# A change to a kernel

A Trainium2 kernel in Tile for eight cores. Each change is traced through the code before it is run; then its result is given, and at the end why.

## The inputs

From the reference program:

~~~python
kernel_name = 'mk_hybrid_d1_jaxref_r8_8b4b0c'
~~~

The reference program's inputs, by name, type and shape, before any split over the cores:

~~~text
L0_attn_a_query: bfloat16 [4, 512, 256]
L0_attn_a_key: bfloat16 [2, 256, 256]
L0_attn_a_value: bfloat16 [2, 256, 256]
L0_attn_a_Wqkv: bfloat16 [768, 256]
L0_attn_a_Wproj: bfloat16 [256, 256]
L0_attn_a_bproj: bfloat16 [256]
L0_attn_b_Wq: bfloat16 [256, 2048]
L0_attn_b_Wk: bfloat16 [256, 2048]
L0_attn_b_Wv: bfloat16 [256, 2048]
L0_attn_b_Wb: bfloat16 [256, 16]
L0_attn_b_bb: bfloat16 [16]
L0_attn_b_Wg: bfloat16 [256, 2048]
L0_attn_b_Wo: bfloat16 [2048, 256]
L0_attn_b_qconv_w: bfloat16 [2048, 4]
L0_attn_b_qconv_b: bfloat16 [2048]
L0_attn_b_kconv_w: bfloat16 [2048, 4]
L0_attn_b_kconv_b: bfloat16 [2048]
L0_attn_b_qn_w: bfloat16 [128]
L0_attn_b_qn_b: bfloat16 [128]
L0_attn_b_kn_w: bfloat16 [128]
L0_attn_b_kn_b: bfloat16 [128]
L0_ffn_w1: bfloat16 [256, 256]
L0_ffn_w3: bfloat16 [256, 256]
L0_ffn_w2: bfloat16 [256, 256]
L0_ffn_wr: bfloat16 [8, 256]
~~~

## The kernel

This version passes the check below. Parts that the changes do not touch are left out, as marked.

~~~python
import numpy as np
from concourse import mybir, bass
from concourse.libnrt import PhysicalAddress, get_dma_mask_from_physical, logical_to_physical_core_id
from concourse.kernels.custom_comms.operand import DstId, remote_transfer
BF = mybir.dt.bfloat16
F32 = mybir.dt.float32
ACT = mybir.ActivationFunctionType
ALU = mybir.AluOpType
AX = mybir.AxisListType
GROUPS = [list(range(8))]
EPS = 1e-5
SAFE = 1e25
def input_shard_spec():
    return {
        "L0_attn_b_Wq": (None, "hbm"),
        "L0_attn_b_Wk": (None, "hbm"),
        "L0_attn_b_Wv": (None, "hbm"),
        "L0_attn_b_Wg": (None, "hbm"),
        "L0_attn_b_Wo": ("hbm", None),
        "L0_attn_b_Wb": (None, "hbm"),
        "L0_attn_b_bb": ("hbm",),
        "L0_attn_b_qconv_w": ("hbm", None),
# ... lines 23 to 26 left out
def p2p(cc, tc, sem, plan, waits):
    for arm in tc.SwitchCoreId([mybir.EngineType.Pool], n=512):
        r = arm.logical % 8
        base = arm.logical - r
        me = int(arm) % 128
        sends = plan(r)
        if not sends:
            cc.wait_entry_barrier(synchronizes=[])
        else:
            taken = 0
            transfers = []
            for d, src, dst, n_eng in sends:
                pd = logical_to_physical_core_id(base + d, arm.node_id_4, trn_type="TRN2")
                free = get_dma_mask_from_physical(me, pd) & ~taken
                mine = [e for e in range(16) if free >> e & 1][:n_eng]
                assert len(mine) == n_eng
                mask = sum(1 << e for e in mine)
                taken |= mask
                pa = PhysicalAddress.from_phys(pd)
                assert pa.rid == arm.pa.rid
                transfers.append(remote_transfer(
                    dst_ids=[DstId(rid=pa.rid, pnc=pa.pnc)], dma_engine_mask=mask,
                    remote_sem=sem.sem, src=src, dst=dst))
            cc.remote_dma_fused(transfers)
        w = waits(r)
        if w:
            cc.wait_inc(sem, w[0], acquire=w[1])
def kernel(tc, ins, outs):
# ... lines 55 to 57 left out
    V, S, G, T = nc.vector, nc.scalar, nc.gpsimd, nc.tensor
# ... lines 59 to 61 left out
    def const(arr, name):
        return nc.inline_tensor(np.ascontiguousarray(arr), name=name)
# ... lines 64 to 75 left out
    with es:
        cst = es.enter_context(tc.sbuf_pool(name="cst", bufs=1))
        wk = es.enter_context(tc.sbuf_pool(name="wk", bufs=2))
        esa = contextlib.ExitStack()
        pa_ = esa.enter_context(tc.sbuf_pool(name="pa", bufs=1))
        wraw = pa_.tile([96, 2, 256], BF, name="wraw")
        xall = pa_.tile([128, 8, 256], BF, name="xall")
        wqkv_d = ins["L0_attn_a_Wqkv"].rearrange("(j r) d -> j r d", j=4)
        def load_x(b, eng):
            eng.dma_start(out=xall[:, 2 * b:2 * b + 2, :],
                          in_=x[b, bass.ds(half * 256, 256), :].rearrange("(q p) d -> p q d", p=128))
# ... lines 87 to 91 left out
        ident = cst.tile([128, 128], BF, name="ident")
        G.memset(ident[:], 1.0)
        G.affine_select(out=ident[:], in_=ident[:], pattern=[[1, 128]], compare_op=ALU.is_equal, fill=0.0, base=0, channel_multiplier=-1)
        def load(name, shape, src, dt=BF, eng=None):
            t = cst.tile(shape, dt, name=name)
            (eng or nc.sync).dma_start(out=t[:], in_=src)
            return t
# ... lines 99 to 104 left out
        cw = cst.tile([128, 2, 8, 4], BF, name="cw")
        cb = cst.tile([128, 2, 8], BF, name="cb")
        for i, nm in ((0, "k"), (1, "q")):
            nc.sync.dma_start(out=cw[:, i, :, :], in_=ins[f"L0_attn_b_{nm}conv_w"].rearrange("(h p) t -> p h t", p=128))
        nv = cst.tile([128, 4], BF, name="nv")
# ... lines 110 to 124 left out
        pall1 = cst.tile([128, 8, 16], F32, name="pall1")
        pall2 = cst.tile([128, 8, 16], F32, name="pall2")
        xrows = cst.tile([8, 8, 256], F32, name="xrows")
        xT = cst.tile([128, 2, 2, 256], BF, name="xT")
        recv = cst.tile([128, 512], BF, name="recv")
        kout = [cst.tile([128, 8, 256], BF, name=f"kout{q}") for q in range(2)]
        kvo = [pa_.tile([128, 2, 392], BF, name=f"kvo{i}") for i in range(2)]
        kvp = [pa_.tile([128, 2, 392], BF, name=f"kvp{i}") for i in range(2)]
        zeros = cst.tile([128, 272], BF, name="zeros")
        V.memset(zeros[:], 0.0)
        neghalf = cst.tile([128, 16], F32, name="neghalf")
        V.memset(neghalf[:], -0.5)
        epst = cst.tile([128, 1], F32, name="epst")
        V.memset(epst[:], EPS)
        onesb = cst.tile([128, 1], BF, name="onesb")
        V.memset(onesb[:], 1.0)
        onesf = cst.tile([128, 128], F32, name="onesf")
        G.memset(onesf[:], 1.0)
        identf = cst.tile([128, 128], F32, name="identf")
# ... lines 144 to 148 left out
        qkt = [pa_.tile([128, 2, 2, 128], BF, name=f"qkt{i}") for i in range(2)]
        QM = [pa_.tile([128, 4, 256], BF, name=f"QM{b}") for b in range(4)]
# ... lines 151 to 156 left out
        def kv_tile(b, own, n):
            t = (kvo if own else kvp)[b // 2][:, b % 2, :]
            return t[:, 128 * n:128 * n + 128], t[:, 256 + 68 * n:324 + 68 * n].rearrange("p (j e) -> p j e", e=17)
# ... lines 160 to 162 left out
        ctxn = cst.tile([128, 2, 256], BF, name="ctxn")
        ctxT = cst.tile([128, 2, 256], BF, name="ctxT")
        x1 = cst.tile([128, 2, 256], F32, name="x1")
        wT = {}
        esq = contextlib.ExitStack()
        psa = esq.enter_context(tc.psum_pool(name="psa", bufs=1))
        def tb(shape, dt=F32):
            return psa.tile(list(shape), dt, name="tb", bufs=2)
        esm = contextlib.ExitStack()
        esm.enter_context(tc.manual_schedule(engines={mybir.EngineType.PE, mybir.EngineType.Activation, mybir.EngineType.DVE, mybir.EngineType.Pool}))
        rden = cst.tile([128, 4, 2, 4, 1], F32, name="rden")
        cpb = [psa.tile([128, 2, 2, 4, 17], F32, name=f"cps{i}") for i in range(2)]
        def clear(n):
            for i in range(n):
                T.matmul(cpb[i % 2][:].rearrange("p b q j e -> p (b q j e)"), zeros[:, 0:128], zeros[:], start=True, stop=False,
                         skip_group_check=True)
        clear(22)
        wmean = wk.tile([96, 2, 1], F32, name="wmean")
        wcen = pa_.tile([96, 2, 256], BF, name="wcen")
        for a in range(2):
            scr = wk.tile([96, 256], F32, name="wscr")
            S.activation(out=scr[:], in_=wraw[:, a, :], func=ACT.Copy, scale=1.0 / 256, accum_out=wmean[:, a, :])
            V.tensor_scalar(out=wcen[:, a, :], in0=wraw[:, a, :], scalar1=wmean[:, a, :], scalar2=None, op0=ALU.subtract)
        RS, XG = {}, {}
        def prep_x(b, copy, name="tb"):
            pt = psa.tile([128, 2, 2, 128], BF, name=name, bufs=2)
            for i in range(2):
                for k in range(2):
                    T.transpose(pt[:, k, i, :], xall[:, 2 * b + i, 128 * k:128 * k + 128], ident[:])
            XG[b] = wk.tile([128, 2, 256], BF, name="xg", bufs=4)
            copy(out=XG[b][:], in_=pt[:].rearrange("p k i t -> p k (i t)"))
        def prep_stats(b):
            st = wk.tile([128, 2, 6], F32, name="lna_st")
            mv = wk.tile([128, 2, 2], F32, name="lna_mv")
            rs = wk.tile([128, 2, 1], F32, name="lna_rs", bufs=4)
            for i in range(2):
                V.bn_stats(out=st[:, i, :], in_=xall[:, 2 * b + i, :])
            RS[b] = mv, rs
            def aggregate():
                for i in range(2):
                    V.bn_aggr(out=mv[:, i, :], in_=st[:, i, :])
            return aggregate
        def prep_rs(b):
            mv, rs = RS[b]
            S.activation(out=rs[:], in_=mv[:, :, 1:2], func=ACT.Ln, bias=epst[:])
            S.activation(out=rs[:], in_=rs[:], func=ACT.Exp, scale=-0.5)
        def prep_qkv(b):
# ... lines 210 to 219 left out
            V.tensor_tensor(out=vo[:, :, :, 0:16], in0=pk[:, :, 128:192].rearrange("p i (j e) -> p i j e", e=16),
                            in1=rs[:].unsqueeze(3).broadcast_to([128, 2, 4, 16]), op=ALU.mult)
        def prep_t(b, copy):
            pts = {}
            for c in (1, 0):
                pts[c] = tb((128, 2, 128), BF)
                for i in range(2):
                    T.transpose(pts[c][:, i, :], qkt[b % 2][:, i, c, :], ident[:])
            copy(out=kvo[b // 2][:, b % 2, 0:256], in_=pts[1][:].rearrange("p i t -> p (i t)"))
            for j in range(4):
                s = slice(32 * j, 32 * j + 32)
                V.tensor_copy(out=QM[b][s, j, :], in_=pts[0][s].rearrange("p i t -> p (i t)"))
        CPS = [cpb[b // 2][:, b % 2] for b in range(4)]
        PE = {}
        units = [(b, own, n) for own in (True, False) for b in range(4) for n in range(2)]
        def u_scores(u):
            b, own, n = units[u]
            ps = psa.tile([128, 4, 256], F32, name="sps", bufs=2)
            for jp in range(2):
                T.matmul(ps[:, 2 * jp:2 * jp + 2, :], kv_tile(b, own, n)[0], QM[b][:, 2 * jp:2 * jp + 2, :], start=True, stop=True)
            pe = wk.tile([128, 4, 256], BF, name="pexp", bufs=3)
            S.activation(out=pe[:], in_=ps[:], func=ACT.Exp, scale=0.25)
            PE[u] = pe
        def u_values(u):
            b, own, n = units[u]
            for j in range(4):
                for q in range(2):
                    T.matmul(CPS[b][:, q, j, :], PE[u][:, j, 128 * q:128 * q + 128], kv_tile(b, own, n)[1][:, j, :],
                             start=False, stop=(not own and n == 1), skip_group_check=True)
        def normalise(b, cps):
            V.reciprocal(out=rden[:, b], in_=cps[:, :, :, 16:17])
            V.tensor_tensor(out=ctxn[:, :, 64 * b:64 * b + 64].rearrange("p q (j e) -> p q j e", e=16), in0=cps[:, :, :, 0:16],
                            in1=rden[:, b].broadcast_to([128, 2, 4, 16]), op=ALU.mult)
        chk = cst.tile([128, 4, 2, 4, 1], F32, name="chk")
        def check(b, cps):
            V.tensor_tensor(out=chk[:, b], in0=cps[:, :, :, 16:17], in1=rden[:, b], op=ALU.max)
        def ctx_t(k, alloc):
            pt = alloc((128, 2, 128), BF)
            for q in range(2):
                T.transpose(pt[:, q, :], ctxn[:, q, 128 * k:128 * k + 128], ident[:])
            V.tensor_copy(out=ctxT[:, k, :], in_=pt[:].rearrange("p q t -> p (q t)"))
        def small_weight(nm, alloc, copy):
            pt = alloc((128, 2, 256), BF)
            for k in range(2):
                for o in range(2):
                    T.transpose(pt[:, k, 128 * o:128 * o + 128], wsmall[nm][:, o, 128 * k:128 * k + 128], ident[:])
            wT[nm] = cst.tile([128, 2, 256], BF, name=nm + "T")
            copy(out=wT[nm][:], in_=pt[:])
        def router_weight(alloc, copy):
            pt = alloc((128, 2, 8), BF)
            for k in range(2):
                T.transpose(pt[:, k, :], wr_raw[:, 128 * k:128 * k + 128], ident[:8, :8])
            copy(out=wrT[:], in_=pt[:])
        wrT = cst.tile([128, 2, 8], BF, name="wrT")
        cmat = cst.tile([128, 128], BF, name="cmat")
        gm = cst.tile([128, 4, 128], BF, name="gm")
        cbf = cst.tile([128, 2, 8], F32, name="cbf")
        diag = cst.tile([128, 16, 2, 2, 64], BF, name="diag")
        wcol = cst.tile([128, 16, 2, 2], BF, name="wcol")
        ident2 = cst.tile([128, 64], BF, name="ident2")
        def constants_b():
            nvf = cst.tile([128, 4], F32, name="nvf")
            G.tensor_copy(out=nvf[:], in_=nv[:])
            vec = cst.tile([128, 4], F32, name="vec")
            G.tensor_tensor(out=vec[:, 0:1], in0=nvf[:, 0:1], in1=nvf[:, 2:3], op=ALU.mult)
            G.tensor_tensor(out=vec[:, 1:2], in0=nvf[:, 2:3], in1=nvf[:, 1:2], op=ALU.mult)
            G.tensor_tensor(out=vec[:, 2:3], in0=nvf[:, 0:1], in1=nvf[:, 3:4], op=ALU.mult)
            pw = cst.tile([128, 128], F32, name="pw")
            G.tensor_scalar(out=pw[:], in0=projm, scalar1=vec[:, 0:1], scalar2=None, op0=ALU.mult)
            gvb = cst.tile([128, 128], F32, name="gvb")
            G.tensor_copy(out=gvb[:], in_=vec[:, 1:2].broadcast_to([128, 128]))
            bqb = cst.tile([128, 128], F32, name="bqb")
            G.tensor_copy(out=bqb[:], in_=nvf[:, 1:2].broadcast_to([128, 128]))
            def m(pcm, i):
                if i == 0:
                    T.matmul(pcm[:, 0:128], projm, pw[:], start=True, stop=True)
                elif i == 1:
                    T.matmul(pcm[:, 128:256], gvb[:], projm, start=True, stop=True)
                else:
                    T.matmul(pcm[:, 256:257], projm, vec[:, 2:3], start=True, stop=True)
                    T.matmul(pcm[:, 257:258], bqb[:], nvf[:, 3:4], start=True, stop=True)
            return nvf, m
        def constants_c(nvf, pcm):
            cms = cst.tile([128, 258], F32, name="cms")
            S.copy(out=cms[:], in_=pcm[:, 0:258])
            cadd = cst.tile([128, 2], F32, name="cadd")
            G.tensor_scalar(out=cadd[:], in0=cms[:, 256:258], scalar1=1.0 / 128, scalar2=None, op0=ALU.mult)
            G.tensor_scalar(out=cmat[:], in0=cms[:, 0:128], scalar1=cadd[:, 0:1], scalar2=None, op0=ALU.add)
            for h in range(4):
                G.tensor_scalar(out=gm[:, h, :], in0=cms[:, 128:256], scalar1=cadd[:, 1:2], scalar2=msk[:, h:h + 1],
                                op0=ALU.add, op1=ALU.mult)
        tiles = [(h, i) for h in range(8) for i in (1, 0)]
        built = [0]
        def tap_weights():
            G.tensor_tensor(out=ident2[:], in0=ident[:, 0:64], in1=ident[:, 64:128], op=ALU.add)
            for b in range(2):
                for o in range(2):
                    src, dst = slice(64 * b, 64 * b + 64), slice(64 * (b ^ o), 64 * (b ^ o) + 64)
                    G.tensor_copy(out=wcol[dst, :, b, :].rearrange("q (h i) p -> q h i p", i=2),
                                  in_=cw[src].rearrange("q i h (p o) -> q h i p o", o=2)[:, :, :, :, o])
        def diagonals(n):
            c = built[0]
            n = min(n, 16 - c)
            if n:
                V.tensor_tensor(out=diag[:, c:c + n].rearrange("q c b p k -> q (c b p) k"),
                                in0=ident2[:].unsqueeze(1).broadcast_to([128, 4 * n, 64]),
                                in1=wcol[:, c:c + n].rearrange("q c b p -> q (c b p)").unsqueeze(2).broadcast_to([128, 4 * n, 64]),
                                op=ALU.mult)
            built[0] += n
        xpb = cst.tile([128, 2, 256], F32, name="xpb")
        def send_kv(i, sem):
            p2p(cc, tc, sem,
                lambda r: [(r ^ 1, kvo[i][:].rearrange("p b c -> p (b c)"), kvp[i][:].rearrange("p b c -> p (b c)"), 8)],
                lambda r: None)
        pt = tb((128, 2, 192), BF)
        for a in range(2):
            for k in range(2):
                T.transpose(pt[:, k, 96 * a:96 * a + 96], wcen[:, a, 128 * k:128 * k + 128], ident[:96, :96])
        aggregate = prep_stats(0)
        wqkvT = pa_.tile([128, 2, 192], BF, name="wqkvT")
# ... lines 340 to 344 left out
        prep_rs(0)
        prep_x(1, S.copy, "sps")
        clear(3)
        aggregate = prep_stats(1)
# ... lines 349 to 352 left out
        prep_t(0, S.copy)
        prep_x(2, S.copy, "sps")
        prep_qkv(1)
        prep_x(3, S.copy, "sps")
        clear(3)
        u_scores(0)
# ... lines 359 to 382 left out
        cc.wait_inc(s_k1, 8, acquire=[kvp[1][:]])
        nvf, cmm = constants_b()
        u_scores(6)
        u_values(4)
        u_scores(7)
        u_values(5)
        for u in range(6, 16):
# ... lines 390 to 392 left out
            if u >= 9 and u % 2 == 1:
                normalise((u - 8) // 2, CPS[(u - 8) // 2])
                check((u - 8) // 2, CPS[(u - 8) // 2])
            if u == 7:
                small_weight("wproj", tb, V.tensor_copy)
            if u == 8:
                V.tensor_tensor(out=xpb[:], in0=xown[:], in1=bproj[:].unsqueeze(1).broadcast_to([128, 2, 256]), op=ALU.add)
            if u == 13:
                ctx_t(0, tb)
            if u == 14:
                pcm = tb((128, 260))
                for i in range(3):
                    cmm(pcm, i)
            if u in (8, 9, 10):
                small_weight(("w1", "w3", "w2")[u - 8], tb, V.tensor_copy)
            if u == 11:
                router_weight(tb, V.tensor_copy)
            if 9 <= u < 13:
                diagonals(2)
        cmax = cst.tile([128, 1], F32, name="cmax")
        V.reduce_max(out=cmax[:], in_=chk[:].rearrange("p b q j o -> p (b q j o)"), axis=AX.X)
        bad = cst.tile([128, 1], BF, name="bad")
        V.tensor_scalar(out=bad[:], in0=cmax[:], scalar1=SAFE, scalar2=None, op0=ALU.is_gt)
        ctx_t(1, tb)
        pbad = tb((1, 1))
        T.matmul(pbad[:], bad[:], onesb[:], start=True, stop=True)
        nbad = cst.tile([1, 1], mybir.dt.int32, name="nbad")
        S.copy(out=nbad[:], in_=pbad[:])
        constants_c(nvf, pcm)
        esq.close()
        esm.close()
        psb = es.enter_context(tc.psum_pool(name="psb", bufs=1))
        def bank(shape=(128, 512), dt=F32):
            return psb.tile(list(shape), dt, name="bk", bufs=8)
        es.enter_context(tc.manual_schedule(engines={mybir.EngineType.PE, mybir.EngineType.Activation, mybir.EngineType.DVE}))
        x1q = [x1[:, q, :] for q in range(2)]
        def project_a(q):
            po = bank((128, 256))
            for k in range(2):
                T.matmul(po[:], ctxT[:, k, 128 * q:128 * q + 128], wT["wproj"][:, k, :], start=k == 0, stop=k == 1)
            V.tensor_tensor(out=x1[:, q, :], in0=po[:], in1=xpb[:, q, :], op=ALU.add)
        def ln_t(xt, dst, make):
            xnb = [wk.tile([128, 256], BF, name=f"ffx{q}") for q in range(2)]
            st = [wk.tile([128, 6], F32, name=f"ln_st{q}") for q in range(2)]
            mv = [wk.tile([128, 2], F32, name=f"ln_mv{q}") for q in range(2)]
            rs = [wk.tile([128, 1], F32, name=f"ln_rs{q}") for q in range(2)]
            def power(q):
                S.activation(out=rs[q][:], in_=mv[q][:, 1:2], func=ACT.Ln, bias=epst[:])
                S.activation(out=rs[q][:], in_=rs[q][:], func=ACT.Exp, scale=-0.5)
            make(0)
            V.bn_stats(out=st[0][:], in_=xt[:, 0, :])
            make(1)
            V.bn_aggr(out=mv[0][:], in_=st[0][:])
            power(0)
            V.bn_stats(out=st[1][:], in_=xt[:, 1, :])
            V.bn_aggr(out=mv[1][:], in_=st[1][:])
            power(1)
            for q in range(2):
                V.tensor_scalar(out=xnb[q][:], in0=xt[:, q, :], scalar1=mv[q][:, 0:1], scalar2=rs[q][:],
                                op0=ALU.subtract, op1=ALU.mult)
            for q in range(2):
                pt = bank((128, 2, 128), BF)
                for k in range(2):
                    T.transpose(pt[:, k, :], xnb[q][:, 128 * k:128 * k + 128], ident[:])
                V.tensor_copy(out=dst[:, :, 128 * q:128 * q + 128], in_=pt[:])
        xnT1 = cst.tile([128, 2, 256], BF, name="xnT1")
        ln_t(x1, xnT1, project_a)
        unsafe = nc.values_load(nbad[0:1, 0:1], min_val=0, max_val=128)
        with tc.If(unsafe > 0):
            cflat = ctxn[:].rearrange("p q c -> p (q c)")
            with tc.For_i(0, 8, 1) as i:
                for b in range(4):
                    ps = bank()
                    for own in (True, False):
                        t = (kvo if own else kvp)[b // 2][:, b % 2, 0:256]
                        T.matmul(ps[:, 0 if own else 256:256 if own else 512],
                                 QM[b][:].rearrange("p j t -> p (j t)")[:, bass.ds(i * 128, 128)], t, start=True, stop=True)
                    neg = wk.tile([128, 1], F32, name="gneg")
                    V.reduce_max(out=neg[:], in_=ps[:], axis=AX.X)
                    V.tensor_scalar(out=neg[:], in0=neg[:], scalar1=-0.25, scalar2=None, op0=ALU.mult)
                    pr = wk.tile([128, 4, 128], BF, name="gprob")
                    S.activation(out=pr[:].rearrange("p n k -> p (n k)"), in_=ps[:], func=ACT.Exp, scale=0.25, bias=neg[:])
                    pt = bank((128, 4, 128), BF)
                    for n in range(4):
                        T.transpose(pt[:, n, :], pr[:, n, :], ident[:])
                    prT = wk.tile([128, 4, 128], BF, name="gprobT")
                    V.tensor_copy(out=prT[:], in_=pt[:])
                    pc = bank((128, 17))
                    for n in range(4):
                        kv = (kvo if n < 2 else kvp)[b // 2][:, b % 2, :]
                        T.matmul(pc[:], prT[:, n, :], kv[:, bass.ds((i // 2) * 17 + (256 + 68 * (n % 2)), 17)], start=n == 0, stop=n == 3)
                    rd = wk.tile([128, 1], F32, name="grd")
                    V.reciprocal(out=rd[:], in_=pc[:, 16:17])
                    V.tensor_scalar(out=cflat[:, bass.ds((i % 2) * 256 + (i // 2) * 16 + 64 * b, 16)], in0=pc[:, 0:16],
                                    scalar1=rd[:], scalar2=None, op0=ALU.mult)
            for k in range(2):
                ctx_t(k, bank)
            ln_t(x1, xnT1, project_a)
        esa.close()
        pb = es.enter_context(tc.sbuf_pool(name="pb", bufs=1, reuse_waits="tile"))
        kx = pb.tile([128, 8, 512], BF, name="ks")
        qx = pb.tile([128, 8, 512], BF, name="qs")
        gx = pb.tile([128, 8, 512], BF, name="gs")
        vx = pb.tile([128, 4, 1024], BF, name="vs")
        ya = [pb.tile([128, 4, 128], BF, name=f"ya{g}") for g in range(2)]
        rowt = [pb.tile([128, 4, 4], F32, name=f"rowt{g}") for g in range(2)]
        ra = [pb.tile([128, 512], BF, name=f"ra{g}") for g in range(2)]
        rb = [pb.tile([4, 512], F32, name=f"rb{g}") for g in range(2)]
        kb = [pb.tile([128, 512], BF, name=f"kb{i}") for i in range(8)]
        rowb = [pb.tile([128, 512], F32, name=f"rowb{i}") for i in range(6)]
        AHEAD = 6
        pre = [pb.tile([128, 2, 2, 516], BF, name=f"pre{i}") for i in range(4)]
        for t in ya:
            G.memset(t[:], 0.0)
        for t in pre:
            G.memset(t[:, :, :, 0:4], 0.0)
        S.preload_act_table_set("silu_and_others")
        def ffn(xnT, fill=(lambda: None,) * 3):
            ph = [bank((128, 2, 128)) for q in range(2)]
            pl = bank((128, 2, 8))
            h1 = [wk.tile([128, 2, 128], BF, name=f"h1{q}") for q in range(2)]
            h2 = [wk.tile([128, 256], BF, name=f"h2{q}") for q in range(2)]
            for q in range(2):
                for o in range(2):
                    for k in range(2):
                        T.matmul(ph[q][:, o, :], wT["w1"][:, k, 128 * o:128 * o + 128], xnT[:, k, 128 * q:128 * q + 128],
                                 start=k == 0, stop=k == 1)
                for k in range(2):
                    T.matmul(pl[:, q, :], xnT[:, k, 128 * q:128 * q + 128], wrT[:, k, :], start=k == 0, stop=k == 1)
                S.activation(out=h1[q][:], in_=ph[q][:], func=ACT.Silu)
            fill[0]()
            m8 = wk.tile([128, 2, 8], F32, name="m8")
            for q in range(2):
                V.max(out=m8[:, q, :], in_=pl[:, q, :])
            dl = wk.tile([128, 2, 1], F32, name="dl")
            V.tensor_tensor(out=dl[:], in0=m8[:, :, 0:1], in1=m8[:, :, 1:2], op=ALU.subtract)
            th = wk.tile([128, 2, 1], F32, name="th")
            S.activation(out=th[:], in_=dl[:], func=ACT.Tanh, scale=0.5)
            eq = wk.tile([128, 2, 2, 8], F32, name="eq")
            for k in range(2):
                V.tensor_tensor(out=eq[:, k], in0=pl[:], in1=m8[:, :, k:k + 1].broadcast_to([128, 2, 8]), op=ALU.is_equal)
            es_ = wk.tile([128, 2, 8], F32, name="eqs")
            V.tensor_tensor(out=es_[:], in0=eq[:, 0], in1=eq[:, 1], op=ALU.add)
            ed = wk.tile([128, 2, 8], F32, name="eqd")
            V.tensor_tensor(out=ed[:], in0=eq[:, 0], in1=eq[:, 1], op=ALU.subtract)
            V.tensor_tensor(out=ed[:], in0=ed[:], in1=th[:].broadcast_to([128, 2, 8]), op=ALU.mult)
            gt = wk.tile([128, 2, 8], BF, name="gt")
            V.tensor_tensor(out=gt[:], in0=ed[:], in1=es_[:], op=ALU.add)
            for q in range(2):
                ph2 = bank((128, 256))
                for k in range(2):
                    T.matmul(ph2[:], h1[q][:, k, :], wT["w3"][:, k, :], start=k == 0, stop=k == 1)
                S.activation(out=h2[q][:], in_=ph2[:], func=ACT.Silu)
            fill[1]()
            part = wk.tile([128, 2, 8], F32, name="fpart")
            pp = bank((128, 2, 8))
            for o in range(2):
                for q in range(2):
                    T.matmul(pp[:, o, :], h2[q][:, 128 * o:128 * o + 128], gt[:, q, :], start=q == 0, stop=q == 1)
            fill[2]()
            V.tensor_scalar(out=part[:], in0=pp[:], scalar1=0.5, scalar2=None, op0=ALU.mult)
            return part
        def ffn_rows(pall):
            totb = wk.tile([128, 2, 8], BF, name="totb")
            with nc.allow_low_precision(reason="the sum is rounded once, as an operand of the next product"):
                V.reduce_sum(out=totb[:].rearrange("p o e -> p (o e)"), in_=pall[:].rearrange("p r c -> p c r"), axis=AX.X)
            py = bank((8, 256))
            for k in range(2):
                T.matmul(py[:], totb[:, k, :], wT["w2"][:, k, :], start=k == 0, stop=k == 1)
            return py
        def xmov(k):
            return xT[:, :, k, :]
        def gate(h):
            pg = bank()
            for k in range(2):
                T.matmul(pg[:], bw["Wg"][:, k, 128 * h:128 * h + 128], xmov(k), start=k == 0, stop=k == 1)
            S.activation(out=gx[:, h, :], in_=pg[:], func=ACT.Silu)
        def vproj(n, c, copy):
            pv = bank()
            for k in range(2):
                T.matmul(pv[:], xT[:, n // 2, k, 128 * (n % 2):128 * (n % 2) + 128],
                         bw["Wv"][:, k, 512 * c:512 * c + 512], start=k == 0, stop=k == 1)
            copy(out=vx[:, n, 512 * c:512 * c + 512], in_=pv[:])
        dsts = {1: kx, 0: qx}
        wnm = {1: "Wk", 0: "Wq"}
        sqs = {}
        def stage_p(c):
            h, i = tiles[c]
            pp = bank()
            for k in range(2):
                T.matmul(pp[:], bw[wnm[i]][:, k, 128 * h:128 * h + 128], xmov(k), start=k == 0, stop=k == 1)
            for b in range(2):
                s = slice(64 * b, 64 * b + 64)
                on_act = c % 2 == 0 if c < AHEAD else c % 4 == 0
                (S.copy if on_act else V.tensor_copy)(out=pre[h % 4][s, c % 2, b, 4:516], in_=pp[s, :])
            if c % 2:
                for b in range(2):
                    s, d = slice(64 * b, 64 * b + 64), slice(64 - 64 * b, 128 - 64 * b)
                    nc.sync.dma_start(out=pre[h % 4][d, :, b, 3:515], in_=pre[h % 4][s, :, b, 4:516])
        xflat = xnT1[:].rearrange("p k t -> p (k t)")
        p2p(cc, tc, s_xt,
            lambda r: [(r, xflat, xT[:, r % 2, :, :].rearrange("p k t -> p (k t)"), 8),
                       (r ^ 1, xflat, xT[:, r % 2, :, :].rearrange("p k t -> p (k t)"), 8)],
            lambda r: None)
        cc.remote_dma_broadcast_einops(xrows[:], x1[0:8, 0, :], remote_sem=s_xr, repeat="R p f -> S p R f")
        cc.wait_inc(s_xt, 16, acquire=[xT[:]])
        def fill_a():
            diagonals(2)
        def fill_b():
            for h in range(2):
                gate(h)
            diagonals(2)
        def fill_c():
            for h in range(2, 5):
                gate(h)
        part1 = ffn(xnT1, (fill_a, fill_b, fill_c))
        cc.remote_dma_broadcast_einops(pall1[:], part1[:].rearrange("p o e -> p (o e)"), remote_sem=s_p1, repeat="R p f -> S p R f")
        cc.wait_inc(s_xr, 16, acquire=[xrows[:]])
# ... lines 611 to 613 left out
        py = ffn_rows(pall1)
        x2r = wk.tile([8, 1, 256], F32, name="x2r")
        V.tensor_tensor(out=x2r[:, 0, :], in0=py[:], in1=xrows[:, 0, :], op=ALU.add)
        yfl = wk.tile([8, 256], F32, name="yfl")
        xr = wk.tile([8, 256], BF, name="xr")
        str_ = wk.tile([8, 6], F32, name="lnr_st")
        mvr = wk.tile([8, 2], F32, name="lnr_mv")
        rsr = wk.tile([8, 1], F32, name="lnr_rs")
        V.bn_stats(out=str_[:], in_=x2r[:, 0, :])
        V.bn_aggr(out=mvr[:], in_=str_[:])
        V.tensor_scalar(out=rsr[:], in0=mvr[:, 1:2], scalar1=EPS, scalar2=None, op0=ALU.add)
        G.tensor_tensor(out=rsr[:], in0=rsr[:], in1=neghalf[:8, 0:1], op=ALU.pow)
        V.tensor_scalar(out=xr[:], in0=x2r[:, 0, :], scalar1=mvr[:, 0:1], scalar2=rsr[:], op0=ALU.subtract, op1=ALU.mult)
        for h in range(5, 8):
            gate(h)
        for c in range(1, 3):
            stage_p(c)
        pt = bank((128, 2, 8), BF)
        for k in range(2):
            T.transpose(pt[:, k, :], xr[:, 128 * k:128 * k + 128], ident[:8, :8])
        dlt = wk.tile([128, 2, 8], F32, name="dlt")
        V.tensor_tensor(out=dlt[:], in0=pt[:], in1=xT[:, 0, :, 0:8], op=ALU.subtract)
        xfix = wk.tile([128, 2, 8], BF, name="xfix")
        for k in range(2):
            V.scalar_tensor_tensor(out=xfix[:, k, :], in0=dlt[:, k, :], scalar=flags[:, 1:2], in1=xT[:, 0, k, 0:8],
                                   op0=ALU.mult, op1=ALU.add)
        for c in range(3, AHEAD):
            stage_p(c)
        V.tensor_copy(out=xT[:, 0, :, 0:8], in_=xfix[:])
        pfx = bank((128, AHEAD, 8))
        for c in range(AHEAD):
            h, i = tiles[c]
# ... lines 646 to 652 left out
        for n in (1, 2):
            for c in range(2):
                vproj(n, c, S.copy if c else V.tensor_copy)
        pgf = bank((128, 8, 8))
        for h in range(8):
            for k in range(2):
                T.matmul(pgf[:, h, :], bw["Wg"][:, k, 128 * h:128 * h + 128], xfix[:, k, :], start=k == 0, stop=k == 1)
        S.activation(out=gx[:, :, 0:8], in_=pgf[:], func=ACT.Silu)
        pz = bank((128, 4, 8))
        for n in range(4):
            for k in range(2):
                T.matmul(pz[:, n, :], xT[:, n // 2, k, 128 * (n % 2):128 * (n % 2) + 128], wb[:, k, :], start=k == 0, stop=k == 1)
        stat = psb.tile([128, 2, 4, 4, 2, 2], F32, name="bk", bufs=8)
        def stage_c(c):
            h, i = tiles[c]
            assert built[0] > c
            pc = bank()
            for p in range(2):
                for b in range(2):
                    T.matmul(pc[64 * b:64 * b + 64, :], diag[:, c, b, p, :], pre[h % 4][:, c % 2, b, 1 + 2 * p:513 + 2 * p],
                             start=p == 0, stop=p == 1, skip_group_check=True)
            S.activation(out=dsts[i][:, h, :], in_=pc[:], func=ACT.Silu, bias=cbf[:, i, h:h + 1])
            sq = wk.tile([128, 512], BF, name="sq", bufs=4)
            (G if c < 14 else V).tensor_tensor(out=sq[:], in0=dsts[i][:, h, :], in1=dsts[i][:, h, :], op=ALU.mult)
            sqs[c] = sq
        def stage_s(h):
            for i, j in ((1, 0), (1, 1), (0, 0), (0, 1)):
                t = sqs[2 * h + 1 - i][:] if j else dsts[i][:, h, :]
                for n in range(4):
                    T.matmul(stat[:, h // 4, n, h % 4, i, j:j + 1], t[:, 128 * n:128 * n + 128], onesb[:], start=True, stop=True)
        mean = pb.tile([128, 4, 8, 2], F32, name="mean")
        var = pb.tile([128, 4, 8, 2], F32, name="var")
        sgm = pb.tile([128, 4, 8, 2], F32, name="sgm")
        lnv = pb.tile([128, 4, 8, 2], F32, name="lnv")
        def variance(g):
            s = slice(4 * g, 4 * g + 4)
            V.tensor_scalar(out=mean[:, :, s], in0=stat[:, g, :, :, :, 0], scalar1=1.0 / 128, scalar2=None, op0=ALU.mult)
            m2 = wk.tile([128, 4, 4, 2], F32, name="m2")
            V.tensor_tensor(out=m2[:], in0=mean[:, :, s], in1=mean[:, :, s], op=ALU.mult)
            V.scalar_tensor_tensor(out=var[:, :, s], in0=stat[:, g, :, :, :, 1], scalar=1.0 / 128, in1=m2[:], op0=ALU.mult, op1=ALU.subtract)
            V.tensor_scalar(out=var[:, :, s], in0=var[:, :, s], scalar1=0.0, scalar2=EPS, op0=ALU.max, op1=ALU.add)
        def sigma(g):
            s = slice(4 * g, 4 * g + 4)
            S.activation(out=lnv[:, :, s], in_=var[:, :, s], func=ACT.Ln)
            S.activation(out=sgm[:, :, s], in_=lnv[:, :, s], func=ACT.Exp, scale=0.5)
        def rows_a(g):
            s = slice(4 * g, 4 * g + 4)
            V.tensor_tensor(out=ya[g][:, :, 0:4], in0=sgm[:, :, s, 1], in1=mean[:, :, s, 1], op=ALU.subtract)
            V.tensor_copy(out=ya[g][:, :, 4:8], in_=sgm[:, :, s, 0])
        def rows_b(g):
            s = slice(4 * g, 4 * g + 4)
            V.scalar_tensor_tensor(out=rowt[g][:], in0=lnv[:, :, s, 0], scalar=-0.5, in1=cum[:, :, s], op0=ALU.mult, op1=ALU.subtract)
            V.scalar_tensor_tensor(out=xcol[:, :, s], in0=lnv[:, :, s, 1], scalar=-0.5, in1=xcol[:, :, s], op0=ALU.mult, op1=ALU.add)
        def rows_t(g):
            pt = bank((128, 512), BF)
            for n in range(4):
                T.transpose(pt[:, 128 * n:128 * n + 128], ya[g][:, n, :], ident[:])
            V.tensor_copy(out=ra[g][:], in_=pt[:])
            pr = bank((4, 512))
            for n in range(4):
                T.matmul(pr[:, 128 * n:128 * n + 128], rowt[g][:, n, :], identf[:], start=True, stop=True)
            V.tensor_copy(out=rb[g][:], in_=pr[:])
            for i in range(4):
                for src, dst in ((ra[g], kb), (rb[g], rowb)):
                    nc.sync.dma_start(out=dst[(4 * g + i) % len(dst)][:], in_=src[i:i + 1, :].unsqueeze(1).broadcast_to([1, 128, 512]))
        def recenter(h):
            (V if h < 2 else G).tensor_tensor(out=kx[:, h, :], in0=kb[h][:], in1=kx[:, h, :], op=ALU.add)
        z = pb.tile([128, 4, 8], F32, name="z")
        sp = pb.tile([128, 4, 8], F32, name="sp")
        cum = pb.tile([128, 4, 8], F32, name="cum")
        xcol = pb.tile([128, 4, 8], F32, name="xcol")
        V.tensor_tensor(out=z[:], in0=pz[:], in1=bbr[:].unsqueeze(1).broadcast_to([128, 4, 8]), op=ALU.add)
        az = pb.tile([128, 4, 8], F32, name="az")
        V.scalar_tensor_tensor(out=az[:], in0=z[:], scalar=-1.0, in1=z[:], op0=ALU.mult, op1=ALU.max)
        def softplus():
            S.activation(out=az[:], in_=az[:], func=ACT.Exp, scale=-1.0)
            S.activation(out=az[:], in_=az[:], func=ACT.Ln, bias=onesf[:, 0:1])
        def cumulate():
            pc = bank((128, 7, 8))
            T.matmul(pc[:, 0:4, :], tri, sp[:], start=True, stop=True)
            T.matmul(pc[:, 4:7, :], onesf[:], sp[:, 0:3, :], start=True, stop=True)
            V.tensor_copy(out=cum[:], in_=pc[:, 0:4, :])
            for m in range(3):
                V.tensor_tensor(out=cum[:, m + 1:4, :], in0=cum[:, m + 1:4, :],
                                in1=pc[:, 4 + m:5 + m, :].broadcast_to([128, 3 - m, 8]), op=ALU.add)
            V.tensor_tensor(out=xcol[:], in0=cum[:], in1=z[:], op=ALU.add)
            V.tensor_tensor(out=xcol[:], in0=xcol[:], in1=sp[:], op=ALU.subtract)
        for h in range(8):
# ... lines 741 to 757 left out
            if h == 2:
                V.tensor_scalar(out=yfl[:], in0=py[:], scalar1=flags[0:8, 0:1], scalar2=None, op0=ALU.mult)
                V.tensor_tensor(out=x1[0:8, 0, :], in0=x1[0:8, 0, :], in1=yfl[:], op=ALU.add)
            if h == 4:
                variance(0)
                S.preload_act_table_set("natural_log_exp_and_others")
                softplus()
                sigma(0)
                S.preload_act_table_set("silu_and_others")
        S.preload_act_table_set("natural_log_exp_and_others")
        OFF = (0, 512, 1024, 896)
        SEG = ((0, 512), (512, 1024), (1024, 1280))
        dts, qts, mts, ogs = {}, {}, {}, {}
        def decay(h):
            dt = wk.tile([128, 1280], BF, name="dt", bufs=3)
            for i in range(4):
                S.activation(out=dt[:, OFF[i]:OFF[i] + 512 - 128 * i], in_=rowb[h % 6][:, 128 * i:512], func=ACT.Exp, bias=xcol[:, i, h:h + 1])
            for base in (0, 896):
                step = 512 if base == 0 else 128
                dv = dt[:, base:base + 2 * step].rearrange("p (b c) -> p b c", b=2)[:, :, 0:128]
                G.affine_select(out=dv, in_=dv, pattern=[[0, 2], [1, 128]], compare_op=ALU.is_ge, fill=0.0, base=0, channel_multiplier=-1)
            dts[h] = dt
        def query(h, copy=S.copy):
            pq = bank()
            T.matmul(pq[:], cmat[:], qx[:, h, :], start=True, stop=False)
            T.matmul(pq[:], gm[:, h % 4, :], ra[h // 4][:], start=False, stop=True)
            qt = wk.tile([128, 512], BF, name="qt")
            copy(out=qt[:], in_=pq[:])
            qts[h] = qt
        def scores(h):
            pas = [bank(), bank(), bank((128, 256))]
            for i in range(4):
                b, o = OFF[i] // 512, OFF[i] % 512
                T.matmul(pas[b][:, o:o + 512 - 128 * i], kx[:, h, 128 * i:128 * i + 128], qts[h][:, 128 * i:512],
                         start=True, stop=True, skip_group_check=True)
            mt = wk.tile([128, 1280], BF, name="mt")
            for b, (lo, hi) in enumerate(SEG):
                V.tensor_tensor(out=mt[:, lo:hi], in0=pas[b][:], in1=dts[h][:, lo:hi], op=ALU.mult)
            mts[h] = mt
        def values(h):
            po = bank()
            for i in range(4):
                T.matmul(po[:, 128 * i:512], vx[:, i, 128 * h:128 * h + 128], mts[h][:, OFF[i]:OFF[i] + 512 - 128 * i],
                         start=i == 0, stop=i == 3, skip_group_check=True)
            og = wk.tile([128, 512], BF, name="og")
            V.tensor_tensor(out=og[:], in0=po[:], in1=gx[:, h, :], op=ALU.mult)
            ogs[h] = og
        recenter(0)
        query(0, V.tensor_copy)
        decay(0)
        vproj(0, 1, V.tensor_copy)
        stage_s(7)
        variance(1)
        sigma(1)
        decay(1)
        for h in range(1, 4):
            recenter(h)
        pso = [psb.tile([128, 2, 256], F32, name="bk", bufs=8) for i in range(2)]
        def project(h):
            for i in range(2):
                first = 256 * half if i else 256 - 256 * half
                for n in range(2):
                    T.matmul(pso[i][:, n, :], ogs[h][:, bass.ds(first + 128 * n, 128)], wo[:, h, :],
                             start=h == 0 and n == 0, stop=h == 7, skip_group_check=True)
        for h in range(8):
            scores(h)
            if h + 1 < 8:
                query(h + 1)
            if h == 0:
                rows_a(1)
                rows_b(1)
            if h == 1:
                rows_t(1)
            if h + 2 < 8:
                decay(h + 2)
                if h >= 2:
                    recenter(h + 2)
            if h >= 1:
                project(h - 1)
            values(h)
        project(7)
        attb = pb.tile([128, 512], BF, name="attb")
        x3 = cst.tile([128, 2, 256], F32, name="x3")
        S.copy(out=attb[:], in_=pso[0][:].rearrange("p q o -> p (q o)"))
        V.tensor_tensor(out=x3[:], in0=pso[1][:], in1=x1[:], op=ALU.add)
        p2p(cc, tc, s_rc, lambda r: [(r ^ 1, attb[:], recv[:], 16)], lambda r: (16, [recv[:]]))
        idle = bank()
        def warm(n):
            for i in range(n):
                T.matmul(idle[:], zeros[:, 0:128], qx[:, 7, :], start=True, stop=True, skip_group_check=True)
        warm(14)
        x3b = [cst.tile([128, 256], BF, name=f"x3b{q}") for q in range(2)]
        def make_x3(q):
            V.tensor_tensor(out=x3[:, q, :], in0=x3[:, q, :], in1=recv[:, 256 * q:256 * q + 256], op=ALU.add)
            S.copy(out=x3b[q][:], in_=x3[:, q, :])
        xnT2 = cst.tile([128, 2, 256], BF, name="xnT2")
        ln_t(x3, xnT2, make_x3)
        S.preload_act_table_set("silu_and_others")
        ov = out.rearrange("b (h q p) d -> p (b h) q d", q=2, p=128)
        for q, sem in enumerate((s_out0, s_out1)):
            cc.remote_dma_broadcast_einops(kout[q][:], x3b[q][:], remote_sem=sem, repeat="R p f -> S p R f")
        cc.wait_inc(s_out0, 16, acquire=[kout[0][:]])
        nc.sync.dma_start(out=ov[:, 1:8, 0, :], in_=kout[0][:, 1:8, :])
        part2 = ffn(xnT2)
        nc.scalar.dma_start(out=ov[8:128, 0, 0, :], in_=kout[0][8:128, 0, :])
        warm(10)
        cc.remote_dma_broadcast_einops(pall2[:], part2[:].rearrange("p o e -> p (o e)"), remote_sem=s_p2, repeat="R p f -> S p R f")
        cc.wait_inc(s_out1, 16, acquire=[kout[1][:]])
        nc.sync.dma_start(out=ov[:, :, 1, :], in_=kout[1][:])
        cc.wait_inc(s_p2, 16, acquire=[pall2[:]])
        py = ffn_rows(pall2)
        orow = wk.tile([8, 256], BF, name="orow")
        V.tensor_tensor(out=orow[:], in0=py[:], in1=x3[0:8, 0, :], op=ALU.add)
        nc.sync.dma_start(out=out[0, 0:8, :], in_=orow[:])
~~~

## The check

Each version is built for the chip and then run in the instruction-level simulator with its race detector on. The run must end, and the outputs must be finite and agree with the reference within bounds. A version can fail by a data race, a semaphore race, a deadlock, NaN or inf, wrong values, a read of memory that it has not written, or a refusal by the build. The simulator fills memory that was never written with NaN and refuses most reads of bytes that still belong to an earlier tile. Tile gives a tile its slot at its first write; tiles of one tag take their slots in the order in which the code first writes them, while other ready work may be reordered; a deadlock over slots is found when the kernel is built.

## Change 1, to the kernel above

~~~diff
--- before.py
+++ after.py
@@ -399,16 +399,16 @@
                 V.tensor_tensor(out=xpb[:], in0=xown[:], in1=bproj[:].unsqueeze(1).broadcast_to([128, 2, 256]), op=ALU.add)
             if u == 13:
                 ctx_t(0, tb)
-            if u == 14:
-                pcm = tb((128, 260))
-                for i in range(3):
-                    cmm(pcm, i)
             if u in (8, 9, 10):
                 small_weight(("w1", "w3", "w2")[u - 8], tb, V.tensor_copy)
             if u == 11:
                 router_weight(tb, V.tensor_copy)
             if 9 <= u < 13:
                 diagonals(2)
+        pcm = psa.tile([128, 260], F32, name="sps", bufs=2)
+        for i in range(3):
+            cmm(pcm, i)
+        constants_c(nvf, pcm)
         cmax = cst.tile([128, 1], F32, name="cmax")
         V.reduce_max(out=cmax[:], in_=chk[:].rearrange("p b q j o -> p (b q j o)"), axis=AX.X)
         bad = cst.tile([128, 1], BF, name="bad")
@@ -418,7 +418,6 @@
         T.matmul(pbad[:], bad[:], onesb[:], start=True, stop=True)
         nbad = cst.tile([1, 1], mybir.dt.int32, name="nbad")
         S.copy(out=nbad[:], in_=pbad[:])
-        constants_c(nvf, pcm)
         esq.close()
         esm.close()
         psb = es.enter_context(tc.psum_pool(name="psb", bufs=1))
@@ -431,7 +430,11 @@
             for k in range(2):
                 T.matmul(po[:], ctxT[:, k, 128 * q:128 * q + 128], wT["wproj"][:, k, :], start=k == 0, stop=k == 1)
             V.tensor_tensor(out=x1[:, q, :], in0=po[:], in1=xpb[:, q, :], op=ALU.add)
-        def ln_t(xt, dst, make):
+        def warm(n, m=272):
+            idle = bank()
+            for i in range(n):
+                T.matmul(idle[:, 0:m], zeros[:, 0:128], zeros[:, 0:m], start=True, stop=True, skip_group_check=True)
+        def ln_t(xt, dst, make, fill=lambda: None):
             xnb = [wk.tile([128, 256], BF, name=f"ffx{q}") for q in range(2)]
             st = [wk.tile([128, 6], F32, name=f"ln_st{q}") for q in range(2)]
             mv = [wk.tile([128, 2], F32, name=f"ln_mv{q}") for q in range(2)]
@@ -450,13 +453,16 @@
             for q in range(2):
                 V.tensor_scalar(out=xnb[q][:], in0=xt[:, q, :], scalar1=mv[q][:, 0:1], scalar2=rs[q][:],
                                 op0=ALU.subtract, op1=ALU.mult)
+            fill()
             for q in range(2):
                 pt = bank((128, 2, 128), BF)
                 for k in range(2):
                     T.transpose(pt[:, k, :], xnb[q][:, 128 * k:128 * k + 128], ident[:])
                 V.tensor_copy(out=dst[:, :, 128 * q:128 * q + 128], in_=pt[:])
         xnT1 = cst.tile([128, 2, 256], BF, name="xnT1")
-        ln_t(x1, xnT1, project_a)
+        ln_t(x1, xnT1, project_a, lambda: warm(8))
+        warm(3)
+        S.preload_act_table_set("silu_and_others")
         unsafe = nc.values_load(nbad[0:1, 0:1], min_val=0, max_val=128)
         with tc.If(unsafe > 0):
             cflat = ctxn[:].rearrange("p q c -> p (q c)")
@@ -488,6 +494,7 @@
             for k in range(2):
                 ctx_t(k, bank)
             ln_t(x1, xnT1, project_a)
+            S.preload_act_table_set("silu_and_others")
         esa.close()
         pb = es.enter_context(tc.sbuf_pool(name="pb", bufs=1, reuse_waits="tile"))
         kx = pb.tile([128, 8, 512], BF, name="ks")
@@ -506,7 +513,6 @@
             G.memset(t[:], 0.0)
         for t in pre:
             G.memset(t[:, :, :, 0:4], 0.0)
-        S.preload_act_table_set("silu_and_others")
         def ffn(xnT, fill=(lambda: None,) * 3):
             ph = [bank((128, 2, 128)) for q in range(2)]
             pl = bank((128, 2, 8))
@@ -550,7 +556,7 @@
                 for q in range(2):
                     T.matmul(pp[:, o, :], h2[q][:, 128 * o:128 * o + 128], gt[:, q, :], start=q == 0, stop=q == 1)
             fill[2]()
-            V.tensor_scalar(out=part[:], in0=pp[:], scalar1=0.5, scalar2=None, op0=ALU.mult)
+            S.activation(out=part[:], in_=pp[:], func=ACT.Copy, scale=0.5)
             return part
         def ffn_rows(pall):
             totb = wk.tile([128, 2, 8], BF, name="totb")
@@ -781,7 +787,7 @@
             pq = bank()
             T.matmul(pq[:], cmat[:], qx[:, h, :], start=True, stop=False)
             T.matmul(pq[:], gm[:, h % 4, :], ra[h // 4][:], start=False, stop=True)
-            qt = wk.tile([128, 512], BF, name="qt")
+            qt = wk.tile([128, 512], BF, name="qt", bufs=3)
             copy(out=qt[:], in_=pq[:])
             qts[h] = qt
         def scores(h):
@@ -803,14 +809,16 @@
             V.tensor_tensor(out=og[:], in0=po[:], in1=gx[:, h, :], op=ALU.mult)
             ogs[h] = og
         recenter(0)
+        recenter(1)
         query(0, V.tensor_copy)
+        query(1, V.tensor_copy)
         decay(0)
         vproj(0, 1, V.tensor_copy)
         stage_s(7)
         variance(1)
         sigma(1)
         decay(1)
-        for h in range(1, 4):
+        for h in range(2, 4):
             recenter(h)
         pso = [psb.tile([128, 2, 256], F32, name="bk", bufs=8) for i in range(2)]
         def project(h):
@@ -821,8 +829,12 @@
                              start=h == 0 and n == 0, stop=h == 7, skip_group_check=True)
         for h in range(8):
             scores(h)
-            if h + 1 < 8:
-                query(h + 1)
+            if h + 2 < 8:
+                query(h + 2)
+            if h >= 1:
+                values(h - 1)
+            if h >= 2:
+                project(h - 2)
             if h == 0:
                 rows_a(1)
                 rows_b(1)
@@ -832,20 +844,15 @@
                 decay(h + 2)
                 if h >= 2:
                     recenter(h + 2)
-            if h >= 1:
-                project(h - 1)
-            values(h)
+        values(7)
+        project(6)
         project(7)
         attb = pb.tile([128, 512], BF, name="attb")
         x3 = cst.tile([128, 2, 256], F32, name="x3")
         S.copy(out=attb[:], in_=pso[0][:].rearrange("p q o -> p (q o)"))
         V.tensor_tensor(out=x3[:], in0=pso[1][:], in1=x1[:], op=ALU.add)
         p2p(cc, tc, s_rc, lambda r: [(r ^ 1, attb[:], recv[:], 16)], lambda r: (16, [recv[:]]))
-        idle = bank()
-        def warm(n):
-            for i in range(n):
-                T.matmul(idle[:], zeros[:, 0:128], qx[:, 7, :], start=True, stop=True, skip_group_check=True)
-        warm(14)
+        warm(26)
         x3b = [cst.tile([128, 256], BF, name=f"x3b{q}") for q in range(2)]
         def make_x3(q):
             V.tensor_tensor(out=x3[:, q, :], in0=x3[:, q, :], in1=recv[:, 256 * q:256 * q + 256], op=ALU.add)
@@ -860,10 +867,10 @@
         nc.sync.dma_start(out=ov[:, 1:8, 0, :], in_=kout[0][:, 1:8, :])
         part2 = ffn(xnT2)
         nc.scalar.dma_start(out=ov[8:128, 0, 0, :], in_=kout[0][8:128, 0, :])
-        warm(10)
+        warm(5)
         cc.remote_dma_broadcast_einops(pall2[:], part2[:].rearrange("p o e -> p (o e)"), remote_sem=s_p2, repeat="R p f -> S p R f")
         cc.wait_inc(s_out1, 16, acquire=[kout[1][:]])
-        nc.sync.dma_start(out=ov[:, :, 1, :], in_=kout[1][:])
+        nc.scalar.dma_start(out=ov[:, :, 1, :], in_=kout[1][:])
         cc.wait_inc(s_p2, 16, acquire=[pall2[:]])
         py = ffn_rows(pall2)
         orow = wk.tile([8, 256], BF, name="orow")
~~~

### Trace

1. The hunks, in order.
 - `pcm` leaves tag `tb` for tag `sps`. The three `cmm` calls and `constants_c` move to just after the `u` loop.
 - `warm(n, m)` is defined early, with its own `bank()` (tag `bk`) and `zeros` as both operands. `ln_t` gains `fill`.
 - `warm(8)`, `warm(3)` and the silu preload now stand before the `If`, and a second preload stands inside it.
 - The last op of `ffn` moves from V to S.
 - `qt` gets `bufs=3`. `query` runs two heads ahead, `values` lags one head and `project` lags two. `recenter(1)` moves earlier.
 - The old `warm` and its `idle` go. The counts become 26 and 5.
 - The output DMA from `kout[1]` moves from sync to scalar.

2. PSUM in pool `psa`. `sps` holds [128,4,256] F32, 4096 bytes or two banks, times 2 slots: 4 banks. `tb` is 2 banks. The two `cps` tiles are 2·2·4·17·4 = 1088 bytes, one bank each: 2 banks. The total is 8. `pcm` is 260·4 = 1040 bytes, so it fits inside an `sps` slot and lies within its first bank; the sum is unchanged.

3. Can `pcm` wait for ever on an `sps` slot? The units run 0 to 15, and each score tile's only reader is its own `S.activation(out=pe[:], in_=ps[:], func=ACT.Exp`. All of those are issued before `pcm`'s first matmul, provided the loop (partly left out) issues its scores in the printed order. `pe` has three slots, freed by `u_values`, also earlier. Nothing after `pcm` is needed to free its slot.

4. `constants_c` earlier: `S.copy(out=cms[:], in_=pcm[:, 0:258])` follows the matmuls that write columns 0:128, 128:256, 256 and 257, so all 258 columns are written. The start flags clear bits, not data, as the Trainium skill's PSUM page says, and each product is a single matmul. The Pool ops read `cms` in SBUF, so GpSimd touches no PSUM. The operands `vec`, `pw`, `gvb` and `bqb` come from `constants_b`, called before the loop. With `pcm` gone, `tb` serves `ctx_t(1, tb)` and `pbad` with less pressure.

5. `warm` operands: the stationary is `zeros[:, 0:128]` and the moving is `zeros[:, 0:m]` with m = 272, exactly the width of `zeros`, filled by `V.memset(zeros[:], 0.0)`. The output is 272·4 = 1088 bytes, within one bank. `idle` is never read, so no unwritten column matters. Each call takes one `bk` slot, and its last accessor is its last matmul. In the first `ln_t` the tiles are `po`, `po`, `idle`, `pt`, `pt`: five of eight.

6. Does the preload before the `If` leave a wrong table? On the untaken path silu is active at the join. On the taken path `ln_t` uses Ln and Exp, then the new inner preload restores silu, so both paths meet in one state. Inside the branch, Exp starts with silu active; the Trainium skill's ScalarE page says a back-end pass places a load before each activation that needs one, so values there do not depend on the hint. The preload follows both `power` calls on ACT in code order.

7. `part` on S: `S.activation(out=part[:], in_=pp[:], func=ACT.Copy, scale=0.5)` reads a PSUM tile of 16 floats and writes fp32 SBUF. ScalarE may read PSUM, and the value equals the old multiply. `fill[2]()` puts gates ahead of it on ACT; they depend on `xT` and not on `part1`. `xT`'s wait stands before `ffn`, and its send needs `xnT1` only, so no cycle between cores arises.

8. `query` two ahead. Before the loop, `query(0)` and `query(1)` need `qx` heads 0 and 1, `ra[0]`, `cmat` and `gm`. Head 1's q tile is c = 3; its `stage_c` call and `rows_t(0)` sit in the partly left out head loop. `query(0)` already needs the same `ra[0]`, and the loop has ended for all heads. At h=2, `query(4)` needs `ra[1]`; `rows_t(1)` is issued at h=1, hence earlier. At h=1, `query(3)` still uses `ra[0]`. At h=5, `query(7)` is the last one.

9. Slots of the rotating SBUF tiles.
 - `qt`: at h, tile h+2 takes the slot of h−1, last read in `scores(h-1)`. For h=1 that is qt3 over qt0. Three suffice.
 - `mt`, two: `scores(h)` writes mt h over h−2, read by `values(h-2)` in trip h−1. At h=2, mt2 replaces mt0, read in trip 1.
 - `og`, two: in trip h, `values(h-1)` writes og h−1 over h−3, read by `project(h-3)` in trip h−1. At the end, og7 replaces og5, and `project(5)` ran at h=7.
 - `dt`, three: dt h+2 over h−1, read in `scores(h-1)`.
 No slot waits for a later instruction.

10. `bk` slots in that loop: `pso` 2, `pas` 3, `pq` 1 and `po` 1 make 7 of 8 for a trip. `pso` is first written by `project(0)` at h=2. At h=1, `rows_t(1)` adds two tiles, but `pso` is not yet held. `stat` is done after `variance(1)`. Order on DVE at h is mt(h), og(h−1), and PE is scores, query, values, project: each consumer follows its producer, and a blocked `pas` waits only on work already issued.

11. Do `values` and `project` still cover every head? `values(h-1)` for h=1..7 gives 0..6, then `values(7)`. `project(h-2)` for h=2..7 gives 0..5, then 6 and 7. The start flag at h == 0, n == 0 is still the first write of each `pso` bank, and stop at 7 the last. `po`'s first matmul (i=0) covers all 512 columns.

12. `recenter(1)` early: it adds `kb[1]` to `kx[:, 1, :]` on V, the engine chosen for h<2, and is followed by `recenter` of 2 and 3. `scores(1)` reads `kx` later. `stage_s(7)`, now after it, reads head 7 only. `rowb[0]` and `rowb[1]` are overwritten only at `rows_t(1)`, after `decay(0)` and `decay(1)`, and Tile tracks the hazard.

13. Scalar DMA: it follows `cc.wait_inc(s_out1, 16, acquire=[kout[1][:]])`, so the read depends on the arrival. ACT may issue DMA. Could ACT stall something the peers need? `part2`, the last ACT product sent, precedes it, and the `x3b` broadcasts precede `ffn`. No ACT compute follows. Its destination, q=1, is disjoint from the q=0 stores and from `out[0, 0:8, :]`.

14. The growth in `wk` is one 1024-byte `qt` slot; the total cannot be formed from the printed lines. No fault was found. The riskiest new access is `query(h + 2)` with its `qt` and `ra[1]`; `bufs=3` and `rows_t(1)` at h == 1 close it. The residue of doubt is SBUF space and the table placement around the `If`. Forecast: it passes.

Verdict before the run: it passes the check (chance of passing: 86 in 100).

### Result

The version passed the check.

## Why change 1 passed

A near version deadlocked:

~~~text
concourse.bass_interp.DeadlockException: Deadlock detected!
Tile bk_1835 (needed by I-1822, BassTileConditionalBlock from kernel.py::467) is waiting for a slot of tag 'bk' (without tag= or offset=, a tile's tag is its name) of pool 'psb' (bufs=8); only 1 of that tag's slots is held (by bk_1760), but this control-flow block can't start until as many are free as its body uses.
If the tiles on a line above must be live at the same time, raise bufs= for their tag or give some of them another tag.
Core 0, ins I-1970, BassTilePoolBoundary (release boundary of pool pa) from kernel.py::498 deadlocked waiting for instruction I-1906, InstMatmult from kernel.py::474 to complete in instruction I-1970
[cut]
~~~

From that version to this one:

~~~diff
--- before.py
+++ after.py
@@ -431,6 +431,6 @@
                 T.matmul(po[:], ctxT[:, k, 128 * q:128 * q + 128], wT["wproj"][:, k, :], start=k == 0, stop=k == 1)
             V.tensor_tensor(out=x1[:, q, :], in0=po[:], in1=xpb[:, q, :], op=ALU.add)
-        idle = bank()
         def warm(n, m=272):
+            idle = bank()
             for i in range(n):
                 T.matmul(idle[:, 0:m], zeros[:, 0:128], zeros[:, 0:m], start=True, stop=True, skip_group_check=True)
~~~

The easiest place to break is a `bk` tile that is alive when `with tc.If(unsafe > 0):` is reached. The near version's message gives the rule: the control-flow block "can't start until as many are free as its body uses". The printed body makes 12 `bk` tiles in the `For_i` body (`ps`, `pt`, `pc` for four `b`), two in `ctx_t` and four in `ln_t`. That is 18 against 8 slots, so likely all 8 must be free.

In the near version `idle = bank()` stood outside `warm`. One tile therefore served `warm(8)` and `warm(3)` before the block, and `warm(26)` and `warm(5)` after it. It could be released only after `warm(5)`, which follows the block, while the block waited for its slot. The message fits: one slot held, by `bk_1760` (likely that `idle`). The `pa` boundary, from `esa.close()`, waits on a matmul, likely one inside the block.

Here `idle = bank()` is the first line of `warm`. The tiles of `warm(8)` and `warm(3)` end with their own matmuls, and the later calls take new tiles after the block. The kernel before the change made its `idle` only after the `If`. The simulator's pass settles nothing about the chip.

The trace in hindsight. The forecast was right. Step 5 came nearest: it says each call "takes one `bk` slot, and its last accessor is its last matmul". That is what frees the slot, but it was set only against "five of eight" in `ln_t`, never against the `If`, which follows `warm(3)`'s tile as well. Step 6 looked at the `If` for tables only, and step 10 counted slots only in the late head loop. Step 14 named `query(h + 2)` as riskiest; the near run shows the `idle` lifetime broke first.

Steps 3 and 8 rested partly on left-out loop lines. The pass settles step 14's doubt about SBUF space.

To carry over. When a change adds a scratch PSUM tile used on both sides of a Tile `If`, check whether one allocation spans the block, and count the block's own tiles of that tag against the slots left free at its start.
